# A change to a kernel

A Trainium2 kernel in raw Bass. Each change is traced through the code before it is run; then its result is given, and at the end why.

## The inputs

From the reference program:

~~~python
kernel_name = 'mk_gnn_preln_d4_gnn_r8_35d8ca'
~~~

The reference program's inputs, by name, type and shape:

~~~text
x: float32 [12500, 64]
src: int32 [212500]
dst: int32 [212500]
edge_attr_32: float32 [212500, 32]
L0_gnn_Wh: float32 [4, 64, 64]
L0_gnn_weight: float32 [256, 64]
L1_gnn_W: float32 [64, 128]
L1_gnn_b: float32 [64]
L2_gnn_W1: float32 [64, 128]
L2_gnn_as1: float32 [8, 16]
L2_gnn_ad1: float32 [8, 16]
L2_gnn_b1: float32 [128]
L2_gnn_W2: float32 [128, 128]
L2_gnn_as2: float32 [8, 16]
L2_gnn_ad2: float32 [8, 16]
L2_gnn_b2: float32 [128]
L2_gnn_W3: float32 [128, 64]
L2_gnn_as3: float32 [1, 64]
L2_gnn_ad3: float32 [1, 64]
L2_gnn_b3: float32 [64]
L2_gnn_Wp: float32 [64, 64]
L2_gnn_bp: float32 [64]
L3_gnn_u: float32 [64]
L3_gnn_W1a: float32 [96, 128]
L3_gnn_b1a: float32 [128]
L3_gnn_W1b: float32 [128, 128]
L3_gnn_b1b: float32 [128]
L3_gnn_W1c: float32 [128, 64]
L3_gnn_b1c: float32 [64]
L3_gnn_W2a: float32 [129, 128]
L3_gnn_b2a: float32 [128]
L3_gnn_W2b: float32 [128, 64]
L3_gnn_b2b: float32 [64]
~~~

## The kernel

This version passes the check below. Parts that the changes do not touch are left out, as marked.

~~~python
from contextlib import ExitStack
import numpy as np
import concourse.bass as bass
from concourse import mybir
F32 = mybir.dt.float32
BF16 = mybir.dt.bfloat16
I32 = mybir.dt.int32
ALU = mybir.AluOpType
ACT = mybir.ActivationFunctionType
AX = mybir.AxisListType
P = 128
N = 12500
E = 212500
D = 64
DE = 32
NT = -(-N // P)
NP = NT * P
GT = 16
GROUP = GT * P
NG = -(-E // (4 * GROUP)) * 4
IT = NG // 2
T = NG * GT
EP = T * P
TB = T // P
HEADS, CH = 8, 16
# ... lines 26 to 30 left out
QT = 4
QUADS = GT // QT
BANK = 512
CHUNK = NT // 7
CHUNKS = [slice(t, t + CHUNK) for t in range(0, NT, CHUNK)]
G4 = range(4)
B2 = range(2)
# ... lines 38 to 40 left out
class Tally:
    def __init__(self, ph, name, per_turn=0, inc=1, ahead=0):
        self.sem, self.per_turn, self.inc, self.ahead = ph.sem(name), per_turn, inc, ahead
    def at(self, it, n):
        return it * (self.per_turn * self.inc) + (n * self.inc + self.ahead)
# ... lines 46 to 57 left out
    def sb(self, name, shape, dt=F32):
        return self.stack.enter_context(self.nc.sbuf_tensor(f"{self.name}_{name}", shape, dt))
    def ps(self, name, shape, dt=F32):
        return self.stack.enter_context(self.nc.psum_tensor(f"{self.name}_{name}", shape, dt))
    def sem(self, name):
        s = self.nc.alloc_semaphore(f"{self.name}_{name}")
        self.sems.append(s)
        return s
# ... lines 66 to 88 left out
def scatter(e, table, index, rows, bound=None):
# ... lines 90 to 124 left out
class Kernel:
# ... lines 126 to 128 left out
    def sb(self, name, shape, dt=F32):
        return self.top.enter_context(self.nc.sbuf_tensor(name, shape, dt))
    def dram(self, name, shape, dt=F32):
        return self.nc.dram_tensor(name, shape, dt, kind="Internal").ap()
    def constants(self):
        self.x = self.sb("x", [P, NT, D])
        self.feat = self.sb("feat", [P, NT, 2 * D])
        self.ident = self.sb("ident", [P, P])
# ... lines 137 to 139 left out
        self.iota_part = self.sb("iota_part", [P, 1])
# ... lines 141 to 153 left out
        ph = Phase(self.nc, "const")
# ... lines 155 to 174 left out
        ph.run(gpsimd=gpsimd, vector=vector)
    def destinations(self, ph, known):
# ... lines 177 to 183 left out
        ps, off_ps = both[:, 0:P], both[:, P:P + 1]
        loaded = [Tally(ph, f"d_loaded{k}", 1, 16) for k in B2]
        ints = Tally(ph, "d_ints", 4)
        split = Tally(ph, "d_split", 2, ahead=2)
# ... lines 188 to 239 left out
    def first_pass(self, table, out, last):
        ph = Phase(self.nc, "e0")
        U = len(G4) * QUADS
        source, out_v = by_group(self.pairs_d), by_group(out)
        ends_v = last.rearrange("a (g t) c -> g a t c", t=GT)
        rows = self.edge_rows
        key = [ph.sb(f"key{k}", [P, GT]) for k in G4]
        got = [ph.sb(f"got{k}", [P, GT, D]) for k in G4]
        equal = [ph.sb(f"equal{k}", [P, GT, P]) for k in B2]
# ... lines 249 to 259 left out
        turns = ph.sem("turns")
# ... lines 261 to 263 left out
        dist = [ph.sb(f"dist{k}", [P, QT, P], BF16) for k in B2]
# ... lines 265 to 268 left out
        split = Tally(ph, "split", len(G4), ahead=len(G4))
# ... lines 270 to 277 left out
        equal_v = by_group(self.equal_d)
# ... lines 279 to 311 left out
        def at(q):
            return q // QUADS, slice((q % QUADS) * QT, (q % QUADS + 1) * QT)
        def sync(e):
            def clear(g, v, zeros):
                to = v.rearrange("(g p r) c -> g p (r c)", g=NG, p=P)
# ... lines 317 to 456 left out
        def scalar(e):
            def hot_rows(it, q):
# ... lines 459 to 461 left out
                for i in range(QT):
                    t = tiles.start + i
                    e.activation(dist[q % 2][:, i, :], self.iota_free[:, :], ACT.Abs, scale=-1.0,
                                 bias=part_f[k % 2][:, 1, 1, t:t + 1]).then_inc(dist_made.sem, 1)
                e.wait_ge(dist_made.sem, dist_made.at(it, (q + 1) * QT))
                e.wait_ge(counted.sem, counted.at(it, q - 1))
                e.activation(hot[q % 2][:, 1, 1, :, :], dist[q % 2][:, :, :], ACT.Relu, scale=-1.0,
                             bias=one[:, :]).then_inc(hots_a.sem, 1)
# ... lines 470 to 551 left out
        ph.run(sync=sync, gpsimd=gpsimd, vector=vector, scalar=scalar, tensor=tensor)
    def sort(self):
        ph = Phase(self.nc, "sort0")
# ... lines 555 to 558 left out
        num = [ph.sb(f"num{k}", [P, 3, 2, GT]) for k in B2]
# ... lines 560 to 562 left out
        junk = [ph.sb(f"junk{k}", [P, 2, P]) for k in B2]
# ... lines 564 to 569 left out
        dist = [ph.sb(f"dist{k}", [P, P]) for k in B2]
        ps_bc = [ph.ps(f"ps_bc{k}", [P, BANK]) for k in B2]
        ps_hi = [ph.ps(f"ps_hi{k}", [P, BANK]) for k in B2]
        ps_look = [ph.ps(f"ps_look{k}", [P, BANK]) for k in B2]
        ps_table = ph.ps("ps_table", [P, BANK])
        U = 2 * GT
        loaded = [Tally(ph, f"loaded{k}", 1, 48) for k in B2]
        ints = Tally(ph, "ints", 4)
        split = Tally(ph, "split", 2)
        filled = Tally(ph, "filled", 2, ahead=2)
        bcast = Tally(ph, "bcast", U)
        bc_read = Tally(ph, "bc_read", U, ahead=2)
        bc_seen = Tally(ph, "bc_seen", U, ahead=2)
# ... lines 583 to 590 left out
        moved = [Tally(ph, f"moved{k}", 1, GT * 32, ahead=16) for k in B2]
        first, table0, ready, turns = (ph.sem(k) for k in ("first", "table0", "ready", "turns"))
# ... lines 593 to 605 left out
        def vector(e):
# ... lines 607 to 610 left out
            e.memset(one[:, :], 1.0).then_inc(ready, 1)
            def values(it, s):
                k, t = divmod(s, GT)
# ... lines 614 to 616 left out
                e.tensor_tensor_reduce(out=junk[s % 2][:, 1, :], in0=ps_look[s % 2][:, 0:P], in1=hot[s % 2][:, 1, :],
                                       scale=1.0, scalar=0.0, op0=ALU.mult, op1=ALU.add,
                                       accum_out=base[k][:, t:t + 1]).then_inc(look_read.sem, 1)
            def place(it, k):
                e.wait_ge(look_read.sem, look_read.at(it, (k + 1) * GT))
                e.wait_ge(moved[k].sem, moved[k].at(it, 0))
# ... lines 623 to 626 left out
                e.tensor_scalar(tmp[k][:, 1], pos[k][:, :], 7, GT - 1, ALU.logical_shift_right, ALU.bitwise_and).then_inc(numbers.sem, 1)
# ... lines 628 to 631 left out
            with e.Fori(0, IT) as it:
                for k in B2:
                    e.wait_ge(loaded[k].sem, loaded[k].at(it, 1))
                    e.tensor_scalar(part[k][:, 0], raw[k][:, :, :], 7, None, ALU.logical_shift_right).then_inc(ints.sem, 1)
                    e.tensor_scalar(part[k][:, 1], raw[k][:, :, :], P - 1, None, ALU.bitwise_and).then_inc(ints.sem, 1)
                    e.wait_ge(ints.sem, ints.at(it, 2 * k + 2))
                    e.tensor_copy(num[k][:, 0:2], part[k][:, :, :, :])
                    e.tensor_copy(num[k][:, 2], raw[k][:, :, :]).then_inc(split.sem, 1)
                    e.wait_ge(split.sem, split.at(it, k + 1))
                    e.wait_ge(moved[k].sem, moved[k].at(it, 0))
                    e.tensor_copy(pair[k][:, :, 0], raw[k][:, 0, :])
                    e.tensor_copy(pair[k][:, :, 1], raw[k][:, 1, :]).then_inc(filled.sem, 1)
                    for t in range(GT):
                        s = k * GT + t
                        e.wait_ge(bcast.sem, bcast.at(it, s + 1))
                        e.wait_ge(bc_read.sem, bc_read.at(it, s - 1))
                        e.scalar_tensor_tensor(junk[s % 2][:, 0, :], ps_bc[s % 2][:, 0:P], num[k][:, 2, 0, t:t + 1], self.below[:, :],
                                               ALU.is_equal, ALU.mult, accum_out=rank[k][:, t:t + 1]).then_inc(bc_read.sem, 1)
                        e.wait_ge(updated.sem, updated.at(it, s - 1))
                        e.wait_ge(look_read.sem, look_read.at(it, s - 1))
                        for a in B2:
                            last = e.tensor_scalar(hot[s % 2][:, a, :], self.iota_free[:, :],
                                                   num[k][:, a, 0, t:t + 1], None, ALU.is_equal)
# ... lines 655 to 660 left out
        def tensor(e):
# ... lines 662 to 665 left out
            e.matmul(ps_table[:, 0:P], self.ident[:, :], self.start_pos[:, 0, :], start=True, stop=True).then_inc(first, 1)
            def spread(it, s):
                k, t = divmod(s, GT)
                if t == 0:
                    e.wait_ge(split.sem, split.at(it, k + 1))
                e.wait_ge(bc_read.sem, bc_read.at(it, s - 1))
                e.wait_ge(bc_seen.sem, bc_seen.at(it, s - 1))
                e.transpose(ps_hi[s % 2][:, 0:P], num[k][:, 0, 0, t:t + 1].to_broadcast([P, P]), self.ident[:, :])
                e.transpose(ps_bc[s % 2][:, 0:P], num[k][:, 2, 0, t:t + 1].to_broadcast([P, P]), self.ident[:, :]).then_inc(bcast.sem, 1)
            with e.Fori(0, IT) as it:
                for s in range(U):
# ... lines 677 to 686 left out
                    e.matmul(ps_look[s % 2][:, 0:P], hot_t[s % 2][:, :], table[s % 2][:, :], start=True, stop=True).then_inc(looked.sem, 1)
        def scalar(e):
            e.sem_inc(bc_seen.sem, bc_seen.ahead)
            e.sem_inc(hotted_t.sem, hotted_t.ahead)
            e.wait_ge(first, 1)
            e.activation(table[0][:, :], ps_table[:, 0:P], ACT.Copy).then_inc(table0, 1)
            e.wait_ge(table0, 1)
            e.sem_inc(tabled.sem, tabled.ahead)
            e.wait_ge(ready, 1)
            def distance(it, s):
                e.wait_ge(bcast.sem, bcast.at(it, s + 1))
                e.wait_ge(hotted_t.sem, hotted_t.at(it, s - 1))
                e.activation(dist[s % 2][:, :], ps_hi[s % 2][:, 0:P], ACT.Abs, scale=-1.0, bias=self.iota_part[:, :]).then_inc(bc_seen.sem, 1)
            def one_hot_t(it, s):
                e.wait_ge(bc_seen.sem, bc_seen.at(it, s + 1))
                e.wait_ge(looked.sem, looked.at(it, s - 1))
                e.activation(hot_t[s % 2][:, :], dist[s % 2][:, :], ACT.Relu, scale=-1.0, bias=one[:, :]).then_inc(hotted_t.sem, 1)
            with e.Fori(0, IT) as it:
                for s in range(U):
# ... lines 706 to 711 left out
                    e.activation(table[(s + 1) % 2][:, :], ps_table[:, 0:P], ACT.Copy).then_inc(tabled.sem, 1)
                    if (s + 1) % GT:
                        one_hot_t(it, s + 1)
        def gpsimd(e):
            e.wait_ge(self.attr_copied, 16)
            for k in B2:
                e.dma_start(ph.prime(), self.ident[0:16, 0:1]).then_inc(moved[k].sem, 16)
            with e.Fori(0, IT) as it:
                for k in B2:
                    e.wait_ge(filled.sem, filled.at(it, k + 1))
                    e.wait_ge(placed.sem, placed.at(it, k + 1))
                    e.sem_inc(turns, 1)
                    for t in range(GT):
                        if t and t % QT == 0:
                            e.wait_ge(look_read.sem, look_read.at(it, (k + 1) * GT + t - 2 * QT))
                            e.sem_inc(turns, 1)
                        scatter(e, self.pairs_d, dest[k][:, t:t + 1], pair[k][:, t, :]).then_inc(moved[k].sem, 16)
                        scatter(e, self.attr_d, dest[k][:, t:t + 1], attr[k][:, t, :]).then_inc(moved[k].sem, 16)
            for k in B2:
                e.wait_ge(moved[k].sem, moved[k].at(0, IT))
        ph.run(sync=sync, vector=vector, tensor=tensor, scalar=scalar, gpsimd=gpsimd, when=self.unsorted)
    def sort_rows(self):
# ... lines 734 to 770 stand in the diff
        hotted_lo = Tally(ph, "hotted_lo", U)
        looked = Tally(ph, "looked", U, ahead=4)
# ... lines 773 to 780 stand in the diff
        first, table0, ready, turns, tail_moved = (ph.sem(k) for k in ("first", "table0", "ready", "turns", "tail_moved"))
        spread = SpreadStarts(self, ph, 1, self.own_rows, self.values1, "own")
        def at(q):
            k, i = divmod(q, QUADS)
            return k, range(i * QT, (i + 1) * QT)
        def stepped(e, *parts):
            far = max(reach for reach, part in parts)
            def step(it, s, end=None):
                for reach, part in parts:
                    if s + reach >= 0 and (end is None or s + reach < end):
                        part(e, it, s + reach)
            for s in range(-far, 0):
                step(0, s)
            with e.Fori(0, TURNS - 1) as it:
                for s in range(U):
# ... lines 796 to 810 stand in the diff
            e.tensor_scalar(part[k % 2][:, 0], of, 7, None, ALU.logical_shift_right).then_inc(ints.sem, 1)
            e.tensor_scalar(part[k % 2][:, 1], of, P - 1, None, ALU.bitwise_and).then_inc(ints.sem, 1)
            e.wait_ge(ints.sem, ints.at(it, 2 * k + 2))
            e.tensor_copy(num[b][:, 0:2], part[k % 2][:, :, :])
            e.tensor_copy(num[b][:, 2], of).then_inc(split.sem, 1)
        def next_numbered(e, it, q):
            if q % QUADS == 0:
                numbered(e, it, q // QUADS)
        def dve_hot(e, it, q):
            k, tiles = at(q)
            e.wait_ge(split.sem, split.at(it, k + 1))
            e.wait_ge(updated.sem, updated.at(it, q - 3))
            e.wait_ge(look_read.sem, look_read.at(it, q - 3))
            for t in tiles:
                last = e.tensor_scalar(hot_lo[q % 4][:, t % QT, :], self.iota_free[:, :], num[k % n4][:, 1, t:t + 1], None, ALU.is_equal)
# ... lines 826 to 838 stand in the diff
            e.wait_ge(hotted_lo.sem, hotted_lo.at(it, q + 1))
            e.wait_ge(look_read.sem, look_read.at(it, q))
            for t in tiles:
                last = e.tensor_tensor_reduce(out=junk_l[t % QT][:, :], in0=ps_look[q % 2][:, t % QT, :], in1=hot_lo[q % 4][:, t % QT, :],
                                              scale=1.0, scalar=0.0, op0=ALU.mult, op1=ALU.add, accum_out=base[k][:, t:t + 1])
# ... lines 844 to 849 stand in the diff
            e.wait_ge(moved[k].sem, moved[k].at(it, 0))
            e.tensor_tensor(p, base[k][:, :], rank[k][:, :], ALU.add).then_inc(numbers.sem, 1)
            e.tensor_copy(rows[k][:, :, 0], num[k][:, 2])
            e.wait_ge(numbers.sem, numbers.at(it, 5 * k + 1))
            e.tensor_scalar(d, p, 0x7FFFFFFF ^ (GROUP - 1), None, ALU.bitwise_and).then_inc(numbers.sem, 1)
            e.tensor_scalar(t0, p, P - 1, 4, ALU.bitwise_and, ALU.logical_shift_left).then_inc(numbers.sem, 1)
            e.tensor_scalar(t1, p, 7, GT - 1, ALU.logical_shift_right, ALU.bitwise_and).then_inc(numbers.sem, 1)
            e.wait_ge(numbers.sem, numbers.at(it, 5 * k + 4))
            e.tensor_tensor(d, d, t0, ALU.bitwise_or).then_inc(numbers.sem, 1)
            e.wait_ge(numbers.sem, numbers.at(it, 5 * k + 5))
# ... lines 860 to 882 stand in the diff
            e.wait_ge(hotted_hi.sem, hotted_hi.at(it, q + 1))
            for i in range(QT):
                last = e.matmul(ps_table[:, 0:P], hot_hi[q % 4][:, i, :], hot_lo[q % 4][:, i, :], start=False, stop=True,
                                skip_group_check=True)
            last.then_inc(updated.sem, 1)
        def pe_look(e, it, q):
            e.wait_ge(tabled.sem, tabled.at(it, q))
            e.wait_ge(hotted_t.sem, hotted_t.at(it, q + 1))
            e.wait_ge(look_read.sem, look_read.at(it, q - 1))
            for i in range(QT):
# ... lines 893 to 915 stand in the diff
            for t in tiles:
                e.activation(dist_h[q % 2][:, t % QT, :], self.iota_free[:, :], ACT.Abs, scale=-1.0,
                             bias=num[k % n4][:, 0, t:t + 1]).then_inc(dist_made.sem, 1)
            e.wait_ge(dist_made.sem, dist_made.at(it, (q + 1) * QT))
# ... lines 920 to 928 stand in the diff
            e.wait_ge(updated.sem, updated.at(it, q + 1))
# ... lines 930 to 958 stand in the diff
                        e.wait_ge(look_read.sem, look_read.at(it, (k + 1) * QUADS + t // QT - 2))
                        e.sem_inc(turns, 1)
                    scatter(e, self.sorted_rows, dest[k][:, t:t + 1], rows[k][:, t, :]).then_inc(moved[k].sem, 16)
                if tiles < GT:
                    e.dma_start(by_group(self.sorted_rows)[it * n4 + k, :, tiles:, :], rows[k][:, tiles:, :]).then_inc(tail_moved, 16)
# ... lines 964 to 968 left out
            for k in G4:
                e.wait_ge(moved[k].sem, moved[k].at(0, TURNS) - 16 * (GT - REAL[k]))
            e.wait_ge(tail_moved, 16 * sum(tiles < GT for tiles in REAL))
            spread.end(e)
        ph.run(sync=sync, vector=vector, tensor=tensor, scalar=scalar, gpsimd=gpsimd)
        self.own_kept.stack.close()
    def carried_pass(self, values, out, last):
        ph = Phase(self.nc, "e1")
        tiles_in = TileValues(self, ph, 1, self.table_p3, values)
        keys = TileKeys(self, ph, 1, by_group(self.sorted_rows), F32)
        group_f = ph.sb("group_f", [NG, GT])
        group_in, group_known = ph.sem("group_in"), ph.sem("group_known")
        n4 = len(G4)
        U = n4 * QUADS
        CUTS = 8
        rows_v, values_v, out_v = by_group(self.sorted_rows), by_group(values), by_group(out)
        ends_v = last.rearrange("a (g t) c -> g a t c", t=GT)
        rows = [ph.sb(f"rows{k}", [P, GT, 1 + D]) for k in G4]
        value = [ph.sb(f"value{k}", [P, GT, 3 * D], BF16) for k in G4]
        equal = [ph.sb(f"equal{k}", [P, QT, P], BF16) for k in range(U)]
# ... lines 989 to 992 left out
        ps_fill = [ph.ps(f"ps_fill{k}", [P, QT, P]) for k in B2]
# ... lines 994 to 998 left out
        fills = Tally(ph, "fills", U, ahead=U)
# ... lines 1000 to 1008 left out
        def place(q):
            k, i = divmod(q, QUADS)
            return k % n4, slice(i * QT, (i + 1) * QT), k // n4
        def stepped(e, *parts):
            def step(it, s, end=None):
                for reach, part in parts:
                    if s + reach >= 0 and (end is None or s + reach < end):
                        part(it, s + reach)
            for s in range(-max(reach for reach, part in parts), 0):
                step(0, s)
            with e.Fori(0, TURNS - 1) as it:
                for s in range(U):
                    step(it, s)
            for s in range(U):
                step(TURNS - 1, s, U)
        def sync(e):
            e.dma_start(group_f[:, :], rows_v[:, 0, :, 0]).then_inc(group_in, 16)
            tiles_in.sync(e)
            def load(it, k):
                g = bass.ds(it * n4 + k, 1)
                e.wait_ge(fills.sem, fills.at(it, (k + 1) * QUADS - U))
                e.dma_start(value[k][:, :, :], values_v[g, :, :, :].rearrange("g p t c -> (g p) t c")).then_inc(loaded[k].sem, 16)
                e.wait_ge(less_even.sem, less_even.at(it, ((k + 1) * QUADS - U) // 2))
                e.wait_ge(cut_1.sem, cut_1.at(it, (k + 1) * QUADS - U))
                e.dma_start(rows[k][:, :, :], rows_v[g, :, :, :].rearrange("g p t c -> (g p) t c")).then_inc(loaded[k].sem, 16)
# ... lines 1034 to 1050 left out
        def tensor(e):
            def spread_keys(it, q):
# ... lines 1053 to 1056 left out
                for i in range(QT):
                    last_i = e.transpose(ps_key[q % 4][:, i, :], rows[k][:, tiles.start + i, 0:1].to_broadcast([P, P]), self.ident[:, :])
                last_i.then_inc(spread.sem, 1)
            def spread_rows(it, q):
# ... lines 1061 to 1063 left out
                for i in range(QT):
                    for a in range(3):
                        last_i = e.matmul(ps_fill[q % 2][:, i, 0:D], equal[q % U][:, i, :], value[k][:, tiles.start + i, a * D:(a + 1) * D],
                                          start=a == 0, stop=a == 2)
                last_i.then_inc(fills.sem, 1)
            def sums(it, q):
                e.wait_ge(cut_3.sem, cut_3.at(it, q + 1))
                e.wait_ge(copied.sem, copied.at(it, q - 1))
                for i in range(QT):
                    for a in range(3):
                        last_i = e.matmul(ps_sum[q % 2][:, i, 0:D], equal[q % U][:, i, :], cut[q % CUTS][:, a, i, :],
                                          start=a == 0, stop=a == 2)
                last_i.then_inc(summed.sem, 1)
            e.sem_inc(fills.sem, fills.ahead)
            e.sem_inc(summed.sem, summed.ahead)
            stepped(e, (8, spread_keys), (6, spread_rows), (0, sums))
# ... lines 1080 to 1139 left out
        ph.run(sync=sync, tensor=tensor, vector=vector, scalar=scalar, gpsimd=gpsimd)
    def gat_pass(self, name, table, out, last, values, heads, ch):
        ph = Phase(self.nc, name)
        n4 = len(G4)
        U = n4 * QUADS
        HF = heads * ch
        FG, FO = HF + heads, HF + 2 * heads
        source = by_group(self.pairs_d)
# ... lines 1148 to 1151 left out
        rows = self.edge_rows
        got = [ph.sb(f"got{k}", [P, GT, FG]) for k in G4]
        equal = [ph.sb(f"equal{k}", [P, QT, P]) for k in G4]
# ... lines 1155 to 1165 left out
        turns = ph.sem("turns")
        value = [ph.sb(f"value{k}", [P, GT, HEADS]) for k in G4]
        values_v = by_group(values)
# ... lines 1169 to 1201 left out
        carried = Tally(ph, "carried", 3)
# ... lines 1203 to 1218 left out
        equal_v = by_group(self.equal_d)
        brought = [Tally(ph, f"brought{k}", 1, 16) for k in G4]
# ... lines 1221 to 1242 left out
        def at(q):
            return q // QUADS, slice((q % QUADS) * QT, (q % QUADS + 1) * QT)
        def quad(k, i):
            return k * QUADS + i
        def by_tile(a):
# ... lines 1248 to 1495 left out
        def dve_join(e, it, b):
            to = ends[0][b]
# ... lines 1498 to 1505 left out
        def dve_merge(e, it, b):
            to = ends[0][b]
# ... lines 1508 to 1601 left out
        ph.run(sync=sync, gpsimd=gpsimd, tensor=tensor, vector=vector, scalar=scalar)
    def attr_pass(self, name, table, out, last, weights, own_weights):
        ph = Phase(self.nc, name)
        n4, H = len(G4), 2 * D
        U = n4 * QUADS
        source, out_v, attrs_v, equal_v = (by_group(a) for a in (self.pairs_d, out, self.attr_d, self.equal_d))
# ... lines 1608 to 1615 left out
        rows = self.edge_rows
# ... lines 1617 to 1619 left out
        equal = [ph.sb(f"equal{k}", [P, GT, P]) for k in B2]
# ... lines 1621 to 1626 left out
        brought = [Tally(ph, f"brought{k}", 1, 32) for k in G4]
# ... lines 1628 to 1631 left out
        first = Tally(ph, "first", U, ahead=U)
# ... lines 1633 to 1638 left out
        turns = ph.sem("turns")
        def at(q):
            k, i = divmod(q, QUADS)
            return k, slice(i * QT, (i + 1) * QT)
# ... lines 1643 to 1816 left out
        ph.run(sync=sync, gpsimd=gpsimd, tensor=tensor, vector=vector, scalar=scalar)
    def finish_sums(self, name, s, out, last, FO, heads=0):
        HF = FO - 2 * heads
        ph = Phase(self.nc, name)
        rows = ph.sb("rows", [P, TB, FO])
# ... lines 1822 to 1824 left out
        ps = [ph.ps(f"ps{k}", [P, QT, P]) for k in range(8)]
# ... lines 1826 to 1830 left out
        if heads:
            H = slice(0, heads)
            ch = HF // heads
            m_t, s_t, scale, decay, neg = (ph.sb(k, [heads, T]) for k in ("m_t", "s_t", "scale", "decay", "neg"))
# ... lines 1835 to 1964 left out
        ph.run(sync=sync, gpsimd=gpsimd if heads else None, tensor=tensor, vector=vector, scalar=scalar)
    def block0(self):
        ins = self.ins
        table0 = self.dram("table0", (NP, D))
# ... lines 1969 to 1977 left out
        ph = Phase(self.nc, "b0a")
# ... lines 1979 to 1982 left out
        line = [ph.sb(f"line{k}", [P, T], I32) for k in B2]
# ... lines 1984 to 1995 left out
        def turn(j, v):
            first = CHUNKS[j].start // 2 + QT * v
# ... lines 1998 to 2104 left out
        ph.run(sync=sync, gpsimd=gpsimd, tensor=tensor, vector=vector, scalar=scalar)
        ph = Phase(self.nc, "b0b")
# ... lines 2107 to 2176 left out
        ph.run(sync=sync, gpsimd=gpsimd, tensor=tensor, vector=vector, scalar=scalar)
# ... lines 2178 to 2180 left out
        last = self.dram("last0", (2, T, D))
# ... lines 2182 to 2189 left out
        ph = Phase(self.nc, "b0c")
        agg, ex = ph.sb("agg", [P, NT, D]), ph.sb("ex", [P, CHUNK, D])
        w = ph.sb("w", [D, 2, D])
        bias = ph.sb("bias", [P, D])
# ... lines 2194 to 2272 left out
        ph.run(sync=sync, gpsimd=gpsimd, tensor=tensor, vector=vector, scalar=scalar)
# ... lines 2274 to 2277 left out
        out, last = self.dram("out1", (EP + T, D)), self.dram("last1", (2, T, D))
# ... lines 2279 to 2281 left out
        ph = Phase(self.nc, "b1c")
# ... lines 2283 to 2324 left out
        ph.run(sync=sync, gpsimd=gpsimd, tensor=tensor, vector=vector, scalar=scalar)
        self.gat_tables = opened.table, opened.own
    def gat_layer(self, n, heads, ch, table, own):
        HF = heads * ch
        FG, FO = HF + heads, HF + 2 * heads
        out, last = self.dram(f"gat_out{n}", (EP + T, FO)), self.dram(f"gat_last{n}", (2, len(G4) * GT + T, FO))
        self.gat_pass(f"eg{n}", table, out, last, self.values2, heads, ch)
        return out
    def gat_next(self, n, heads, ch, tables, out, next_heads, next_ch, after=None):
# ... lines 2334 to 2336 left out
        ph = Phase(self.nc, f"g{n}c")
# ... lines 2338 to 2377 left out
        ph.run(sync=sync, gpsimd=gpsimd, tensor=tensor, vector=vector, scalar=scalar)
# ... lines 2379 to 2383 left out
        for n, heads, ch, after in ((1, HEADS, CH, None), (2, 1, D, ins["L2_gnn_Wp"])):
# ... lines 2385 to 2401 left out
        ph = Phase(self.nc, "g3c")
# ... lines 2403 to 2520 left out
        ph.run(sync=sync, gpsimd=close.collect.gpsimd, tensor=tensor, vector=vector, scalar=scalar)
        out, last = self.dram("out3", (EP + T, H)), self.dram("last3", (2, T, H))
        self.attr_pass("e3", table, out, last, (w_attr, bias_a, w_mid, b_rows, one_rows), (w_own, w_right, w_left, w_c_t, w_join, bias_e))
        self.finish_sums("f3", 0, out, last, H)
        ph = Phase(self.nc, "b3c")
# ... lines 2526 to 2553 left out
        ph.run(sync=sync, gpsimd=collect.gpsimd, tensor=tensor, vector=vector, scalar=scalar)
        kept.stack.close()
class Linear:
    def __init__(self, kn, ph, src, weight, cols, steps, ready=None):
        self.src, self.weight, self.cols, self.steps, self.ready, self.ident = src, weight, cols, steps, ready, kn.ident
# ... lines 2559 to 2602 left out
    def __init__(self, kn, ph, name, src, weight, cols, steps, ready, bufs=(2, 2), keep=None, keep_as=ACT.Copy):
        self.keep_as = keep_as
        self.src, self.weight, self.steps, self.ready, self.ident = src, weight, steps, ready, kn.ident
# ... lines 2606 to 2671 left out
    def __init__(self, kn, ph, h=None):
# ... lines 2673 to 2744 left out
        self.c, self.calls, self.turns = Count(), Count(), Count()
# ... lines 2746 to 2760 left out
        self.top, self.ea, self.eb, self.sb = (ph.sb(f"mg_{k}", [P, n, heads]) for k in ("m", "a", "b", "s"))
        self.f = ph.sb("mg_f", [P, n, heads * ch])
        self.ve, self.below, self.exped = (ph.sem(f"mg_{k}") for k in ("ve", "below", "exped"))
        self.c, self.calls, self.turns = Count(), Count(), Count()
    def vector(self, e, to, acc, s, m, rows_in=None):
# ... lines 2766 to 2768 left out
        top, ea, eb, sb, f = self.top[:, :, :], self.ea[:, :, :], self.eb[:, :, :], self.sb[:, :, :], self.f[:, :, :]
# ... lines 2770 to 2794 left out
class GatClose:
    def __init__(self, kn, ph, heads, ch, table, own, out, bias_row, ring=2):
        self.kn, self.heads, self.ch, self.HF, self.table, self.own, self.ring = kn, heads, ch, heads * ch, table, own, ring
        HF, FG, FO = self.HF, self.HF + heads, self.HF + 2 * heads
# ... lines 2799 to 2803 left out
        self.bias = ph.sb("bias", [P, HF])
# ... lines 2805 to 2847 left out
class Collect:
    def __init__(self, kn, ph, to, s, out, m_from=None):
        self.to, self.end_row, self.out = to, kn.end_row[:, s, :], out
        FO = to.shape[2]
        self.parts = [(slice(0, FO), 0.0)] if m_from is None else [(slice(0, m_from), 0.0), (slice(m_from, FO), -BIG)]
# ... lines 2853 to 2867 left out
    def __init__(self, kn, ph, s, rows, values, name="rows"):
        self.rows, self.values, self.start_row = rows, values, kn.start_row[:, s, :]
# ... lines 2870 to 2891 left out
        self.to, self.table, self.ints = kn.links[:, s, :], table, dt is I32
        self.by_tile, self.last = ph.sb("key_by_tile", [NG, GT], dt), ph.sb("key_last", [P, T], dt)
# ... lines 2894 to 2911 left out
    def __init__(self, kn, ph, n, heads, ch, K, hid, ready, ring=None, after=None):
        self.ins, self.n, self.heads, self.HF, self.K, self.hid, self.ring, self.after = kn.ins, n, heads, heads * ch, K, hid, ring, after
# ... lines 2914 to 2925 left out
        self.tiles = TileValues(kn, ph, 0, self.own, kn.values2)
# ... lines 2927 to 3015 left out
        line = np.concatenate([a.pop(k), pad])
# ... lines 3017 to 3032 left out
~~~

## The check

Each version is built for the chip and then run in the instruction-level simulator with its race detector on. The run must end, and the outputs must be finite and agree with the reference within bounds. A version can fail by a data race, a semaphore race, a deadlock, NaN or inf, wrong values, a read of memory that it has not written, or a refusal by the build. The simulator fills memory that was never written with NaN and refuses most reads of bytes that still belong to an earlier tile. The race detector takes semaphore waits and drains, with what follows from them, as order. Queue order serves between TensorE's matmuls and transposes, except in the row-tile case below; on another engine it does not order a compute instruction's write after an earlier compute instruction's read, whatever the distance. It also counts as data races, when nothing orders them, two engines on one PSUM bank and 32-partition quadrant, reads included; two matmuls from different row tiles of one tiling mode into one bank and quadrant; and two Pool instructions in which different Q7 cores both read or both write the same 16 partitions, the cores being counted from each operand's start partition. A wait on an engine's compute instruction covers its earlier compute instructions. Most reads of SBUF or PSUM bytes last written under another tensor's name are refused, padding included.

## Change 1, to the kernel above

~~~diff
--- before.py
+++ after.py
@@ -734,37 +734,43 @@
         ph = Phase(self.nc, "sort1")
         n4 = len(G4)
         U = n4 * QUADS
-        OCT = GT // 2
+        TG = P // GT
+        BLOCKS = NG // TG
         source, equal_v, values_v = by_group(self.pairs_d), by_group(self.equal_d), by_group(self.values_q)
         raw = [ph.sb(f"raw{k}", [P, GT, 2], I32) for k in G4]
         part = [ph.sb(f"part{k}", [P, 2, GT], I32) for k in B2]
         num = [ph.sb(f"num{k}", [P, 3, GT]) for k in G4]
-        equal = [ph.sb(f"equal{k}", [P, GT, P], BF16) for k in G4]
-        value = [ph.sb(f"value{k}", [P, GT, 3 * D], BF16) for k in G4]
+        equal = [ph.sb(f"equal{k}", [P, GT, P], BF16) for k in B2]
+        value = [ph.sb(f"value{k}", [P, GT, 3 * D], BF16) for k in B2]
         rows = [ph.sb(f"rows{k}", [P, GT, 1 + D]) for k in G4]
-        hot_hi = [self.feat[:, k * QT:(k + 1) * QT, 0:D].bitcast(BF16) for k in G4]
-        hot_lo = [ph.sb(f"hot_lo{k}", [P, QT, P], BF16) for k in G4]
+        spare = [self.feat[:, k * QT:(k + 1) * QT, 0:D].bitcast(BF16) for k in range(4 * n4)]
+        hot_hi, hot_lo, junk, dist, dist_h = spare[0:4], spare[4:8], spare[8:12], spare[12:14], spare[14:16]
         hot_t = [ph.sb(f"hot_t{k}", [P, QT, P]) for k in G4]
         table = [ph.sb(f"table{k}", [P, P]) for k in G4]
-        before = ph.sb("before", [P, QT, P])
-        junk = [ph.sb(f"junk{k}", [P, QT, P], BF16) for k in G4]
+        key_line = [ph.sb(f"key_line{k}", [P, GT, P]) for k in B2]
+        high_line = [ph.sb(f"high_line{k}", [P, GT, P], BF16) for k in B2]
+        keys_d, highs_d = self.dram("src_lines", (T, P)), self.dram("src_high_lines", (T, P), BF16)
+        block_raw = [ph.sb(f"block_raw{k}", [P, TG, GT, 2], I32) for k in B2]
+        block_high = [ph.sb(f"block_high{k}", [P, TG, GT], I32) for k in B2]
+        block_num = [ph.sb(f"block_num{k}", [P, 2, TG * GT]) for k in B2]
+        turned_key = [ph.sb(f"turned_key{k}", [P, P]) for k in B2]
+        turned_high = [ph.sb(f"turned_high{k}", [P, P], BF16) for k in B2]
         junk_l = [ph.sb(f"junk_l{k}", [P, P]) for k in G4]
         rank, base = ([ph.sb(f"{name}{k}", [P, GT]) for k in G4] for name in ("rank", "base"))
         pos, dest = ([ph.sb(f"{name}{k}", [P, GT], I32) for k in G4] for name in ("pos", "dest"))
         tmp = [ph.sb(f"tmp{k}", [P, 2, GT], I32) for k in B2]
         one = ph.sb("one", [P, 1])
-        dist = [ph.sb(f"dist{k}", [P, QT, P], BF16) for k in B2]
-        dist_h = [ph.sb(f"dist_h{k}", [P, QT, P], BF16) for k in B2]
-        ps_bc, ps_hi, ps_look = ([ph.ps(f"{name}{k}", [P, QT, P]) for k in B2] for name in ("ps_bc", "ps_hi", "ps_look"))
+        ps_look = [ph.ps(f"ps_look{k}", [P, QT, P]) for k in B2]
         ps_table = ph.ps("ps_table", [P, BANK])
-        ps_fill = ph.ps("ps_fill", [P, OCT, D])
+        ps_fill = [ph.ps(f"ps_fill{k}", [P, QT, 4 * D]) for k in B2]
+        before = ph.ps("before", [P, QT, P])
         loaded = [Tally(ph, f"loaded{k}", 1, 16) for k in G4]
-        brought = [Tally(ph, f"brought{k}", 1, 32) for k in G4]
+        brought = [Tally(ph, f"brought{k}", 2, 32) for k in B2]
         ints = Tally(ph, "ints", 2 * n4)
         split = Tally(ph, "split", n4, ahead=n4)
-        bcast = Tally(ph, "bcast", U)
-        bc_read = Tally(ph, "bc_read", U, ahead=2)
-        bc_seen = Tally(ph, "bc_seen", U, ahead=2)
+        lines_in = [Tally(ph, f"lines_in{k}", 2, 32) for k in B2]
+        ranked = Tally(ph, "ranked", U, ahead=2 * QUADS)
+        high_read = Tally(ph, "high_read", U, ahead=2 * QUADS)
         hotted_t = Tally(ph, "hotted_t", U)
         dist_made = Tally(ph, "dist_made", U * QT)
         hotted_hi = Tally(ph, "hotted_hi", U)
@@ -773,8 +779,12 @@
         look_read = Tally(ph, "look_read", U, ahead=4)
         updated = Tally(ph, "updated", U, ahead=4)
         tabled = Tally(ph, "tabled", U, ahead=1)
-        fills = Tally(ph, "fills", 2 * n4, ahead=2 * n4)
-        carried = Tally(ph, "carried", 2 * n4, ahead=1)
+        fills = Tally(ph, "fills", U, ahead=U)
+        third_copied = Tally(ph, "third_copied", U)
+        two_added = Tally(ph, "two_added", U)
+        carried = Tally(ph, "carried", U, ahead=2)
+        block_in, block_shifted, block_made, block_up, block_down, lines_out = (
+            ph.sem(k) for k in ("block_in", "block_shifted", "block_made", "block_up", "block_down", "lines_out"))
         numbers = Tally(ph, "numbers", 5 * n4)
         placed = Tally(ph, "placed", n4)
         moved = [Tally(ph, f"moved{k}", 1, GT * 16, ahead=16) for k in G4]
@@ -796,15 +806,58 @@
                     step(it, s)
             for s in range(U):
                 step(TURNS - 1, s, U)
+        def block_load(e, b):
+            e.dma_start(block_raw[b % 2][:, :, :, :].rearrange("p g t c -> p g (t c)"),
+                        source[b * TG:(b + 1) * TG, :, :, :].rearrange("g p t c -> p g (t c)")).then_inc(block_in, 16)
+        def block_store(e, b):
+            e.wait_ge(block_down, 2 * (b + 1))
+            e.dma_start(keys_d[b * P:(b + 1) * P, :], turned_key[b % 2][:, :]).then_inc(lines_out, 16)
+            e.dma_start(highs_d[b * P:(b + 1) * P, :], turned_high[b % 2][:, :]).then_inc(lines_out, 16)
+        def block_numbers(e, b):
+            e.wait_ge(block_in, 16 * (b + 1))
+            e.tensor_scalar(block_high[b % 2][:, :, :], block_raw[b % 2][:, :, :, 1], 7, None, ALU.logical_shift_right).then_inc(block_shifted, 1)
+            if b >= 2:
+                e.wait_ge(block_up, b - 1)
+            by_tile = block_num[b % 2][:, :, :].rearrange("p a (g t) -> p a g t", t=GT)
+            e.tensor_copy(by_tile[:, 0], block_raw[b % 2][:, :, :, 1]).then_inc(block_made, 1)
+            e.wait_ge(block_shifted, b + 1)
+            e.tensor_copy(by_tile[:, 1], block_high[b % 2][:, :, :]).then_inc(block_made, 1)
+        def block_turn(e, b):
+            e.wait_ge(block_made, 2 * (b + 1))
+            if b >= 2:
+                e.wait_ge(block_down, 2 * (b - 1))
+            for a in B2:
+                last = e.transpose(ps_look[b % 2][:, a, :], block_num[b % 2][:, a, :], self.ident[:, :])
+            last.then_inc(block_up, 1)
+        def block_copy(e, b):
+            e.wait_ge(block_up, b + 1)
+            if b >= 2:
+                e.wait_ge(lines_out, 32 * (b - 1))
+            e.activation(turned_key[b % 2][:, :], ps_look[b % 2][:, 0, :], ACT.Copy).then_inc(block_down, 1)
+            e.activation(turned_high[b % 2][:, :], ps_look[b % 2][:, 1, :], ACT.Copy).then_inc(block_down, 1)
+        def line(a, g):
+            return a.rearrange("(g t) p -> g (t p)", t=GT)[g, :].to_broadcast([P, GT * P])
         def sync(e):
+            for b in B2:
+                block_load(e, b)
+            for b in range(BLOCKS):
+                block_store(e, b)
+                if b + 2 < BLOCKS:
+                    e.wait_ge(block_made, 2 * (b + 1))
+                    block_load(e, b + 2)
+            e.wait_ge(lines_out, 32 * BLOCKS)
             with e.Fori(0, TURNS) as it:
                 for k in G4:
                     g = bass.ds(it * n4 + k, 1)
                     e.wait_ge(split.sem, split.at(it, k + 1 - n4))
                     e.dma_start(raw[k][:, :, :], source[g, :, :, :].rearrange("g p t c -> (g p) t c")).then_inc(loaded[k].sem, 16)
-                    e.wait_ge(fills.sem, fills.at(it, (k + 1 - n4) * 2))
-                    e.dma_start(equal[k][:, :, :], equal_v[g, :, :, :].rearrange("g p t c -> (g p) t c")).then_inc(brought[k].sem, 16)
-                    e.dma_start(value[k][:, :, :], values_v[g, :, :, :].rearrange("g p t c -> (g p) t c")).then_inc(brought[k].sem, 16)
+                    e.wait_ge(ranked.sem, ranked.at(it, (k - 1) * QUADS))
+                    e.dma_start(key_line[k % 2][:, :, :].rearrange("p t e -> p (t e)"), line(keys_d, g)).then_inc(lines_in[k % 2].sem, 16)
+                    e.wait_ge(high_read.sem, high_read.at(it, (k - 1) * QUADS))
+                    e.dma_start(high_line[k % 2][:, :, :].rearrange("p t e -> p (t e)"), line(highs_d, g)).then_inc(lines_in[k % 2].sem, 16)
+                    e.wait_ge(fills.sem, fills.at(it, (k - 1) * QUADS))
+                    e.dma_start(equal[k % 2][:, :, :], equal_v[g, :, :, :].rearrange("g p t c -> (g p) t c")).then_inc(brought[k % 2].sem, 16)
+                    e.dma_start(value[k % 2][:, :, :], values_v[g, :, :, :].rearrange("g p t c -> (g p) t c")).then_inc(brought[k % 2].sem, 16)
         def numbered(e, it, k):
             b, of = k % n4, raw[k % n4][:, :, 1]
             e.wait_ge(loaded[b].sem, loaded[b].at(it, 1 + k // n4))
@@ -826,13 +879,13 @@
             last.then_inc(hotted_lo.sem, 1)
         def dve_rank(e, it, q):
             k, tiles = at(q)
-            e.wait_ge(bcast.sem, bcast.at(it, q + 1))
-            e.wait_ge(bc_read.sem, bc_read.at(it, q))
+            e.wait_ge(lines_in[k % 2].sem, lines_in[k % 2].at(it, k // 2 + 1))
+            e.wait_ge(ranked.sem, ranked.at(it, q))
             for t in tiles:
                 n = t % QT + 1
-                last = e.scalar_tensor_tensor(junk[n - 1][:, 0:n, :], ps_bc[q % 2][:, 0:n, :], num[k % n4][:, 2, t:t + 1],
+                last = e.scalar_tensor_tensor(junk[n - 1][:, 0:n, :], key_line[k % 2][:, tiles.start:t + 1, :], num[k % n4][:, 2, t:t + 1],
                                               before[:, QT - n:QT, :], ALU.is_equal, ALU.mult, accum_out=rank[k % n4][:, t:t + 1])
-            last.then_inc(bc_read.sem, 1)
+            last.then_inc(ranked.sem, 1)
         def dve_base(e, it, q):
             k, tiles = at(q)
             e.wait_ge(looked.sem, looked.at(it, q + 1))
@@ -844,6 +897,14 @@
             last.then_inc(look_read.sem, 1)
             if q % QUADS == QUADS - 1:
                 place(e, it, k)
+        def dve_carry(e, it, q):
+            k, tiles = at(q)
+            b, parts = k % n4, ps_fill[q % 2]
+            to = rows[b][:, tiles.start:tiles.stop, 1:]
+            e.wait_ge(third_copied.sem, third_copied.at(it, q + 1))
+            e.tensor_tensor(to, to, parts[:, :, D:2 * D], ALU.add).then_inc(two_added.sem, 1)
+            e.wait_ge(two_added.sem, two_added.at(it, q + 1))
+            e.tensor_tensor(to, to, parts[:, :, 0:D], ALU.add).then_inc(carried.sem, 1)
         def place(e, it, k):
             d, p, (t0, t1) = dest[k][:, :], pos[k][:, :], (tmp[k % 2][:, 0], tmp[k % 2][:, 1])
             e.wait_ge(look_read.sem, look_read.at(it, (k + 1) * QUADS))
@@ -860,23 +921,17 @@
             e.tensor_tensor(d, d, t1, ALU.bitwise_or).then_inc(placed.sem, 1)
         def vector(e):
             e.sem_inc(split.sem, split.ahead)
-            e.sem_inc(bc_read.sem, bc_read.ahead)
+            e.sem_inc(ranked.sem, ranked.ahead)
             e.sem_inc(look_read.sem, look_read.ahead)
+            e.sem_inc(carried.sem, carried.ahead)
             e.memset(one[:, :], 1.0).then_inc(ready, 1)
             e.memset(before[:, 0:QT - 1, :], 1.0).then_inc(ready, 1)
             e.tensor_copy(before[:, QT - 1, :], self.below[:, :]).then_inc(ready, 1)
             e.wait_ge(ready, 3)
-            stepped(e, (4, next_numbered), (3, dve_hot), (2, dve_rank), (0, dve_base))
+            for b in range(BLOCKS):
+                block_numbers(e, b)
+            stepped(e, (4, next_numbered), (3, dve_hot), (2, dve_rank), (1, dve_carry), (0, dve_base))
             e.sem_inc(look_read.sem, QUADS)
-        def pe_spread(e, it, q):
-            k, tiles = at(q)
-            e.wait_ge(split.sem, split.at(it, k + 1))
-            e.wait_ge(bc_read.sem, bc_read.at(it, q - 1))
-            e.wait_ge(bc_seen.sem, bc_seen.at(it, q - 1))
-            for a, ps in ((0, ps_hi), (2, ps_bc)):
-                for t in tiles:
-                    last = e.transpose(ps[q % 2][:, t % QT, :], num[k % n4][:, a, t:t + 1].to_broadcast([P, P]), self.ident[:, :])
-            last.then_inc(bcast.sem, 1)
         def pe_update(e, it, q):
             e.wait_ge(tabled.sem, tabled.at(it, q))
             e.wait_ge(hotted_lo.sem, hotted_lo.at(it, q + 1))
@@ -893,23 +948,21 @@
                 last = e.matmul(ps_look[q % 2][:, i, :], hot_t[q % 4][:, i, :], table[q % 4][:, :], start=True, stop=True)
             last.then_inc(looked.sem, 1)
         def pe_carry(e, it, q):
-            o, odd = divmod(q, 2)
-            if odd:
-                k = o // 2
-                e.wait_ge(brought[k].sem, brought[k].at(it, 1))
-                e.wait_ge(carried.sem, carried.at(it, o))
-                for i in range(OCT):
-                    t = (o % 2) * OCT + i
-                    for a in range(3):
-                        last = e.matmul(ps_fill[:, i, :], equal[k][:, t, :], value[k][:, t, a * D:(a + 1) * D],
-                                        start=a == 0, stop=a == 2)
-                last.then_inc(fills.sem, 1)
+            k, tiles = at(q)
+            e.wait_ge(brought[k % 2].sem, brought[k % 2].at(it, k // 2 + 1))
+            e.wait_ge(carried.sem, carried.at(it, q - 1))
+            for t in tiles:
+                last = e.matmul(ps_fill[q % 2][:, t % QT, 0:3 * D], equal[k % 2][:, t, :], value[k % 2][:, t, :], start=True, stop=True)
+            last.then_inc(fills.sem, 1)
         def tensor(e):
             e.sem_inc(looked.sem, looked.ahead)
             e.sem_inc(updated.sem, updated.ahead)
             e.sem_inc(fills.sem, fills.ahead)
             e.matmul(ps_table[:, 0:P], self.ident[:, :], self.start_pos[:, 1, :], start=True, stop=True).then_inc(first, 1)
-            stepped(e, (3, pe_spread), (2, pe_update), (1, pe_look), (0, pe_carry))
+            for b in range(BLOCKS):
+                block_turn(e, b)
+            e.wait_ge(block_down, 2 * BLOCKS)
+            stepped(e, (2, pe_update), (1, pe_look), (1, pe_carry))
         def act_hot(e, it, q):
             k, tiles = at(q)
             e.wait_ge(split.sem, split.at(it, k + 1))
@@ -920,9 +973,11 @@
             e.wait_ge(updated.sem, updated.at(it, q - 3))
             e.activation(hot_hi[q % 4][:, :, :], dist_h[q % 2][:, :, :], ACT.Relu, scale=-1.0, bias=one[:, :]).then_inc(hotted_hi.sem, 1)
         def act_hot_t(e, it, q):
-            e.wait_ge(bcast.sem, bcast.at(it, q + 1))
-            e.activation(dist[q % 2][:, :, :], ps_hi[q % 2][:, :, :], ACT.Abs, scale=-1.0, bias=self.iota_part[:, :]).then_inc(bc_seen.sem, 1)
-            e.wait_ge(bc_seen.sem, bc_seen.at(it, q + 1))
+            k, tiles = at(q)
+            e.wait_ge(lines_in[k % 2].sem, lines_in[k % 2].at(it, k // 2 + 1))
+            e.activation(dist[q % 2][:, :, :], high_line[k % 2][:, tiles.start:tiles.stop, :], ACT.Abs, scale=-1.0,
+                         bias=self.iota_part[:, :]).then_inc(high_read.sem, 1)
+            e.wait_ge(high_read.sem, high_read.at(it, q + 1))
             e.wait_ge(looked.sem, looked.at(it, q - 3))
             e.activation(hot_t[q % 4][:, :, :], dist[q % 2][:, :, :], ACT.Relu, scale=-1.0, bias=one[:, :]).then_inc(hotted_t.sem, 1)
         def act_table(e, it, q):
@@ -930,29 +985,29 @@
             e.wait_ge(looked.sem, looked.at(it, q - 2))
             e.activation(table[(q + 1) % 4][:, :], ps_table[:, 0:P], ACT.Copy).then_inc(tabled.sem, 1)
         def act_carry(e, it, q):
-            o, odd = divmod(q, 2)
-            if odd:
-                k, i = divmod(o, 2)
-                e.wait_ge(fills.sem, fills.at(it, o + 1))
-                if i == 0:
-                    e.wait_ge(moved[k].sem, moved[k].at(it, 0))
-                e.activation(rows[k][:, i * OCT:(i + 1) * OCT, 1:], ps_fill[:, :, :], ACT.Copy).then_inc(carried.sem, 1)
+            k, tiles = at(q)
+            b = k % n4
+            e.wait_ge(fills.sem, fills.at(it, q + 1))
+            if q % QUADS == 0:
+                e.wait_ge(moved[b].sem, moved[b].at(it, k // n4))
+            e.activation(rows[b][:, tiles.start:tiles.stop, 1:], ps_fill[q % 2][:, :, 2 * D:3 * D], ACT.Copy).then_inc(third_copied.sem, 1)
         def scalar(e):
-            e.sem_inc(bc_seen.sem, bc_seen.ahead)
-            e.sem_inc(carried.sem, carried.ahead)
+            e.sem_inc(high_read.sem, high_read.ahead)
             e.wait_ge(first, 1)
             e.activation(table[0][:, :], ps_table[:, 0:P], ACT.Copy).then_inc(table0, 1)
             e.wait_ge(table0, 1)
             e.sem_inc(tabled.sem, tabled.ahead)
             e.wait_ge(ready, 3)
-            stepped(e, (3, act_hot), (3, act_hot_t), (2, act_table), (0, act_carry))
+            for b in range(BLOCKS):
+                block_copy(e, b)
+            stepped(e, (3, act_hot), (3, act_hot_t), (2, act_table), (1, act_carry))
         def gpsimd(e):
             for k in G4:
                 e.dma_start(ph.prime(), self.ident[0:16, 0:1]).then_inc(moved[k].sem, 16)
             spread.gpsimd(e, lambda e, j: None)
             def group(it, k, tiles):
                 e.wait_ge(placed.sem, placed.at(it, k + 1))
-                e.wait_ge(carried.sem, carried.at(it, (k + 1) * 2))
+                e.wait_ge(carried.sem, carried.at(it, (k + 1) * QUADS))
                 e.sem_inc(turns, 1)
                 for t in range(tiles):
                     if t and t % QT == 0:
~~~

### Trace

1. The diff, hunk by hunk.
- Allocation: `equal`, `value` drop to two buffers. `spare` puts `hot_hi`, `hot_lo`, `junk`, `dist`, `dist_h` in `self.feat`. Line buffers, block buffers and two DRAM tensors are new. `before` moves to PSUM, `ps_bc`/`ps_hi` go, and `ps_fill` becomes two of `[P, QT, 4 * D]`.
- Tallies: `bcast`, `bc_read`, `bc_seen` give way to `lines_in`, `ranked`, `high_read`. `fills` and `carried` count per quad. There are plain semaphores `block_in`, `block_shifted`, `block_made`, `block_up`, `block_down`, `lines_out`.
- Block functions: a 13-block prologue over sync, vector, tensor and scalar. The sync loop loads lines.
- `dve_rank` reads `key_line`; `dve_carry` is new.
- `pe_spread` is removed; `pe_carry` and `act_carry` go per quad; `act_hot_t` reads `high_line`; the gpsimd wait on `carried` is rescaled.

2. Sizes. NG = 104, T = 1664, TG = 8, BLOCKS = 13, U = 16. SBUF removed per partition: equal 8192, value 12288, hot_lo 4096, before 2048, junk 4096, dist and dist_h 4096, in all 34816 bytes. Added: key_line 16384, high_line 8192, block_raw 2048, block_high 1024, block_num 2048, turned 1536, in all 31232. SBUF use shrinks. PSUM: ps_look 2 banks, ps_table 1, ps_fill 2 × 4 KiB = 4, before 1, which is 8; the old list also made 8. Space is sufficient.

3. Legality. `dve_rank` has `key_line` in SBUF and `before` in PSUM, so one PSUM tensor input. `dve_carry` has `to` in SBUF and `parts` in PSUM. `pe_carry` writes 192 fp32 columns at a 1 KiB stride, two tiles to a bank, each a single `start=True, stop=True`, so a cleared written-bit loses no partial sum. `spare` reaches feat tile 63 of 98. What else may need feat then is in unseen lines.

4. `num` reuse after removing `pe_spread` and its waits on split, bc_read and bc_seen. Does `numbered` for group K+4 overwrite live values? It runs at s = 4K+12, after `dve_base` at 4K+11 waited on `looked`. That PE work waited on `tabled`, an ACT increment after `act_hot` of group K. On the vector side, `e.wait_ge(ranked.sem, ranked.at(it, q))` and the numbers chain cover its own reads. Ordered.

5. Line buffers. For it=0, k=2, `ranked.at(0, 4)` = 12 = ahead 8 + four quads, so group 0 has been ranked before `key_line[0]` is refilled. `high_read` does the same for high_line. `lines_in[0]` reaches 32 before any rank of group 0 runs, so group 2's increments start above that target. `brought[0]` is likewise guarded by `fills.at(0, 4)` = 20.

6. Carry chain. `pe_carry` q=2 waits `carried.at(0, 1)` = 3: two ahead plus quad 0, the previous user of `ps_fill[0]`. ACT copies part three, DVE waits `third_copied`, then adds twice with `two_added` between. Same-bank accesses by ACT, DVE and PE are chained. For a deadlock: `dve_carry(s+1)` needs `act_carry(s+1)`, which needs `pe_carry(s+1)`; that needs carry s-1, done two steps earlier. No cycle shows.

7. Block prologue, compute side. `block_num` reuse is guarded by `e.wait_ge(block_up, b - 1)`. `ps_look` reuse is guarded by `block_down >= 2 * (b - 1)`. The tensor engine waits `block_down` 26 before the main loop takes `ps_look`. Each of these semaphores has one compute engine incrementing it in order.

8. `block_in`. Sync issues `for b in B2: block_load(e, b)`: loads 0 and 1, into `block_raw[0]` and `block_raw[1]`, both ending `.then_inc(block_in, 16)`, with no wait between. Vector runs `e.wait_ge(block_in, 16 * (b + 1))`, for b=0 a wait for 16. Can anything but load 0 satisfy it? The Trainium skill's DMA page states that a DMA's 16 is made of separate engine completions and that completion is not FIFO per issuing engine. It warns that two in-flight DMAs sharing one semaphore let the wait for the first pass on the second's increments. With load 1 outstanding, 10 from load 0 and 6 from load 1 give 16. Then `block_numbers(0)` reads `block_raw[0]` before it has landed. Sharing a queue does not order the increments of these two loads.

9. Does a later line close it? For b=0 no other wait precedes the `tensor_scalar` on `block_raw[0]`. A middle trip: load 2 is issued after `block_made` 2, load 3 after `block_made` 4. Vector's b=2 wait for 48 comes after block 1 is made, which is what lets sync issue load 3 while load 2 may still be in flight. The ambiguity repeats. At b=12 all 13 loads must sum to 208, so only the last wait is exact. The main-loop semaphores `loaded[k]` and `brought[k]` are one per buffer; `block_in` is one for two buffers.

10. `lines_out`. Each `block_store` adds 32 from two DMAs. `block_copy` at b=2 waits `lines_out >= 32`. Store 1 waits only for `block_down` 4, not for store 0, so stores 0 and 1 can be in flight together and their four DMAs can mix to reach 32. `turned_key[0]` can then be overwritten while store 0 still reads it. The final `e.wait_ge(lines_out, 32 * BLOCKS)` is a full total, so the DRAM lines are complete before they are read.

11. `line(...)` takes row g of `(t p)` broadcast to P partitions. Block column g*16+t, transposed, is DRAM row of the same tile, so the values match.

12. Weighing. Steps 8 and 10 are the same fault: one semaphore counts DMAs for two buffers, with partial waits. Step 8 comes first, at the opening vector wait of the phase, and needs no unusual schedule to be ambiguous. It would also expose unordered data on `block_raw`, but the wait that different increments can meet is the direct fault. The forecast is a semaphore race on `block_in`, with a data race as the alternative report.

Verdict before the run: it fails with a semaphore race (chance of passing: 9 in 100).

### Result

The version failed with a semaphore race.

~~~text
SemaphoreRace: DVE (I-10499) waits for semaphore $125 sort1_block_in >= 16, which can be met by SP (I-7965) (incremented it to 16) and also by SP (I-7966) (incremented it to 32): on hardware the wait may pass after either.
~~~

## Trying a fix

Step 8 found it: DVE's wait `sort1_block_in >= 16` can be met by SP I-7965 or I-7966, the loads for `block_raw[0]` and `block_raw[1]`. Each buffer needs its own semaphore and count. `lines_out`, in step 10, has the same slip and needs the same split.

~~~diff
--- before.py
+++ after.py
@@ -784,6 +784,7 @@
         two_added = Tally(ph, "two_added", U)
         carried = Tally(ph, "carried", U, ahead=2)
-        block_in, block_shifted, block_made, block_up, block_down, lines_out = (
-            ph.sem(k) for k in ("block_in", "block_shifted", "block_made", "block_up", "block_down", "lines_out"))
+        block_in, lines_out = ([ph.sem(f"{name}{k}") for k in B2] for name in ("block_in", "lines_out"))
+        block_shifted, block_made, block_up, block_down = (
+            ph.sem(k) for k in ("block_shifted", "block_made", "block_up", "block_down"))
         numbers = Tally(ph, "numbers", 5 * n4)
         placed = Tally(ph, "placed", n4)
@@ -809,11 +810,11 @@
         def block_load(e, b):
             e.dma_start(block_raw[b % 2][:, :, :, :].rearrange("p g t c -> p g (t c)"),
-                        source[b * TG:(b + 1) * TG, :, :, :].rearrange("g p t c -> p g (t c)")).then_inc(block_in, 16)
+                        source[b * TG:(b + 1) * TG, :, :, :].rearrange("g p t c -> p g (t c)")).then_inc(block_in[b % 2], 16)
         def block_store(e, b):
             e.wait_ge(block_down, 2 * (b + 1))
-            e.dma_start(keys_d[b * P:(b + 1) * P, :], turned_key[b % 2][:, :]).then_inc(lines_out, 16)
-            e.dma_start(highs_d[b * P:(b + 1) * P, :], turned_high[b % 2][:, :]).then_inc(lines_out, 16)
+            e.dma_start(keys_d[b * P:(b + 1) * P, :], turned_key[b % 2][:, :]).then_inc(lines_out[b % 2], 16)
+            e.dma_start(highs_d[b * P:(b + 1) * P, :], turned_high[b % 2][:, :]).then_inc(lines_out[b % 2], 16)
         def block_numbers(e, b):
-            e.wait_ge(block_in, 16 * (b + 1))
+            e.wait_ge(block_in[b % 2], 16 * (b // 2 + 1))
             e.tensor_scalar(block_high[b % 2][:, :, :], block_raw[b % 2][:, :, :, 1], 7, None, ALU.logical_shift_right).then_inc(block_shifted, 1)
             if b >= 2:
@@ -833,5 +834,5 @@
             e.wait_ge(block_up, b + 1)
             if b >= 2:
-                e.wait_ge(lines_out, 32 * (b - 1))
+                e.wait_ge(lines_out[b % 2], 32 * (b // 2))
             e.activation(turned_key[b % 2][:, :], ps_look[b % 2][:, 0, :], ACT.Copy).then_inc(block_down, 1)
             e.activation(turned_high[b % 2][:, :], ps_look[b % 2][:, 1, :], ACT.Copy).then_inc(block_down, 1)
@@ -846,5 +847,6 @@
                     e.wait_ge(block_made, 2 * (b + 1))
                     block_load(e, b + 2)
-            e.wait_ge(lines_out, 32 * BLOCKS)
+            for k in B2:
+                e.wait_ge(lines_out[k], 32 * ((BLOCKS + 1 - k) // 2))
             with e.Fori(0, TURNS) as it:
                 for k in G4:
~~~

Load b + 2 follows `block_made` of block b, so it follows the wait on its own semaphore. Store b follows `block_copy(b)`, whose wait counts the b // 2 earlier stores of that buffer. The final counts are 7 and 6 stores, 224 and 192. Two more semaphores are needed. The main risk is a later fault this one hid, most likely in the unseen use of `self.feat`; the printed main-loop waits appear ordered. Chance of passing: 77 in 100.

The patched version passed the check.

The run bears out the split of `block_in`. It does not test `lines_out` alone, since the failing run never reported that one, and the patched version was not run on a chip. The patch cures the fault: each load keeps its place and two blocks may still be in flight. It gives up only two semaphores. The risk named for `self.feat` rested on left-out lines; this check showed no fault there.

## Why change 1 failed

The deciding rule is in the message (the wait "may pass after either") and on the Trainium skill's DMA page: completion is not FIFO per issuing engine, and each in-flight slot needs its own semaphore.

Before the change no block loads existed; `loaded` already had one semaphore per buffer.

A chip could meet the fault: the skill page reports stale partitions measured on trn2 with two DMAs sharing a semaphore. Here `tensor_scalar` could read `block_raw[0]` before it landed (not run).

The trace in hindsight. The forecast was right, and step 8 decided it. Step 9 is false in "no other wait precedes the `tensor_scalar`": vector runs `e.wait_ge(ready, 3)` first, though that covers only its own three setup writes. Step 12's "opening vector wait of the phase" is false for the same reason; the `block_in` wait is second. Step 10's second fault is sound by the code, but the failing run did not report it; the patched version removes it with `lines_out[b % 2]`. Step 3's doubt about `feat` rested on left-out lines; the failing run does not settle it, but the patched version leaves `spare` unchanged and passed the check.

To carry over. When a change adds double-buffered DMA loads or stores, check whether two DMAs that can be in flight together increment one semaphore under a partial-count wait. Give each in-flight slot its own semaphore, or order the later DMA after the wait or after the increments that the wait counts. DMAs may share one semaphore where every wait counts all those that can be in flight.
